# A change to a kernel

A Trainium2 kernel in raw Bass. Each change is traced through the code before it is run; then its result is given, and at the end why.

## The inputs

From the reference program:

~~~python
kernel_name = 'mk_adaln_d1_jaxref_r4_15fa87'
_drawn_inputs = setup_inputs
def setup_inputs(seed: int=0):
    np.random.seed(seed)
    _w = jnp.asarray
    def _L0_attn_setup():
        import jax, jax.numpy as jnp
        import numpy as np
        import math
        B, L, D, H = (32, 128, 1024, 32)
        HD = D // H
        key = jax.random.key(seed)
        ks = jax.random.split(key, 9)
        s = 1.0 / math.sqrt(D)
        return {'x': jax.random.normal(ks[0], (B, L, D), jnp.float32), 'Wq': jax.random.normal(ks[1], (D, D), jnp.float32) * s, 'bq': jax.random.normal(ks[2], (D,), jnp.float32) * s, 'Wk': jax.random.normal(ks[3], (D, D), jnp.float32) * s, 'bk': jax.random.normal(ks[4], (D,), jnp.float32) * s, 'Wv': jax.random.normal(ks[5], (D, D), jnp.float32) * s, 'bv': jax.random.normal(ks[6], (D,), jnp.float32) * s, 'Wo': jax.random.normal(ks[7], (D, D), jnp.float32) * s, 'bo': jax.random.normal(ks[8], (D,), jnp.float32) * s}
    _L0_attn_in = _L0_attn_setup()
    def _L0_ffn_setup():
        import jax, jax.numpy as jnp
        import numpy as np
        LORA_SCALE = 16.0 / jnp.sqrt(16.0)
        TOP_K = 2
        key = jax.random.key(seed)
        k1, k2, k3, k4 = jax.random.split(key, 4)
        B_, S, D, O, E, R = (4, 512, 1024, 1024, 4, 16)
        x = jax.random.normal(k1, (B_, S, D), dtype=jnp.float32)
        router_w = jax.random.normal(k2, (E, D), dtype=jnp.float32) * 0.02
        A = jax.random.normal(k3, (E, R, D), dtype=jnp.float32) * 0.02
        B = jax.random.normal(k4, (O,), dtype=jnp.float32)
        B = jax.random.normal(k4, (E, O, R), dtype=jnp.float32) * 0.02
        return {'x': x, 'router_w': router_w, 'A': A, 'B': B}
    _L0_ffn_in = _L0_ffn_setup()
    _L0_c = _w((lambda *s: np.random.randn(*s).astype(np.float32) * 0.05)(4, 1024))
    _L0_wmod = _w((lambda *s: np.random.randn(*s).astype(np.float32) * 0.05)(1024, 6 * 1024) * 1024 ** (-0.5))
    _d = {'L0_attn_x': _L0_attn_in['x'], 'L0_attn_Wq': _L0_attn_in['Wq'], 'L0_attn_bq': _L0_attn_in['bq'], 'L0_attn_Wk': _L0_attn_in['Wk'], 'L0_attn_bk': _L0_attn_in['bk'], 'L0_attn_Wv': _L0_attn_in['Wv'], 'L0_attn_bv': _L0_attn_in['bv'], 'L0_attn_Wo': _L0_attn_in['Wo'], 'L0_attn_bo': _L0_attn_in['bo'], 'L0_ffn_router_w': _L0_ffn_in['router_w'], 'L0_ffn_A': _L0_ffn_in['A'], 'L0_ffn_B': _L0_ffn_in['B'], 'L0_c': _L0_c, 'L0_wmod': _L0_wmod}
    _x0 = _d['L0_attn_x']
    _d['L0_attn_x'] = jax.random.normal(jax.random.fold_in(jax.random.key(seed), 1), (4, 1024, 1024), dtype=_x0.dtype)
    del _x0
    return _d
def setup_inputs(seed=0):
    import zlib
    import numpy as np
    out = dict(_drawn_inputs(seed))
    spreads = {}
    factors = {'L0_attn_bq': 61.738, 'L0_attn_bk': 64.0, 'L0_attn_bv': 6.779, 'L0_attn_bo': 7.477}
    for name, (base, spread) in spreads.items():
        noise = np.random.default_rng([zlib.crc32(name.encode()), seed]).standard_normal(out[name].shape)
        drawn = base * np.exp(spread * noise) if base else spread * noise
        out[name] = jnp.asarray(drawn.astype(out[name].dtype))
    for name, factor in factors.items():
        out[name] = (out[name] * factor).astype(out[name].dtype)
    return out
~~~

## The kernel

This version passes the check below. Parts that the changes do not touch are left out, as marked.

~~~python
from contextlib import ExitStack
from itertools import zip_longest
import numpy as np
import concourse.bass as bass
from concourse import mybir
F32 = mybir.dt.float32
F32R = mybir.dt.float32r
BF16 = mybir.dt.bfloat16
ALU = mybir.AluOpType
ACT = mybir.ActivationFunctionType
AX = mybir.AxisListType
P = 128
BANK = 512
HEADS = 32
# ... lines 15 to 42 left out
def adaln_block(nc, x, Wq, bq, Wk, bk, Wv, bv, Wo, bo, router_w, lora_a, lora_b, c, wmod, out):
    NB, L, D = x.shape
    KT = D // P
    TT = L // P
    HD = D // HEADS
    HG = P // HD
# ... lines 49 to 51 left out
    QC = L // BANK
    NG = NB * KT
    SCALE = float(HD) ** -0.5
    QK_ROWS = 3 * HD
# ... lines 56 to 60 left out
    qk_split = nc.dram_tensor("qk_split", [NG, 4, P, L], F32).ap()
    v_tok = nc.dram_tensor("v_tok", [NG, P, TT, P], F32).ap()
    att_raw = nc.dram_tensor("att_raw", [NB, KT, P, L], F32).ap()
    att_sum = nc.dram_tensor("att_sum", [NB, KT, HG, L], F32).ap()
    att_inv = nc.dram_tensor("att_inv", [NB, KT, HG, L], F32).ap()
    wo_split = nc.dram_tensor("wo_split", [2, P, KT, D], F32).ap()
    with ExitStack() as top:
        def keep(name, shape, dt=F32):
            return top.enter_context(nc.sbuf_tensor(name, shape, dt))
# ... lines 70 to 79 left out
        slot_1_loaded = top.enter_context(nc.semaphore("slot_1_loaded"))
        first_loaded = [top.enter_context(nc.semaphore(f"first_loaded{i}")) for i in range(2)]
        first_divided, first_hi, first_lo = (top.enter_context(nc.semaphore(f"first_{n}")) for n in ("divided", "hi", "lo"))
        out_stored = [top.enter_context(nc.semaphore(f"out_stored{i}")) for i in range(2)]
        with ExitStack() as early:
            def hold(name, shape, dt=F32):
                return early.enter_context(nc.sbuf_tensor(name, shape, dt))
            CT = BANK // P
# ... lines 88 to 101 left out
            with ExitStack() as weights:
# ... lines 103 to 107 left out
                slot_1_q = nc.alloc_sbuf_tensor_at("slot_1_q", [QK_ROWS + 1, HG, L], F32R, offset=natural_at)
                slot_1_k = nc.alloc_sbuf_tensor_at("slot_1_k", [QK_ROWS + 1, HG, L], F32R, offset=natural_at + 4 * HG * L)
# ... lines 110 to 117 left out
            CW = 2 * P
# ... lines 119 to 123 left out
def prepare(nc, s):
    tally = s["tally"]
    (NB, D, KT, NR, ER, E, R, ident, bias_col, mod1_col, silu_c, down_t, up_t, mod_rows) = (
        s[n] for n in "NB D KT NR ER E R ident bias_col mod1_col silu_c down_t up_t mod_rows".split())
    (xn, x_loaded, w_nat, w_raw, w_hi, w_lo, row_mask, mask_b, ident_b, QC, TT) = (
        s[n] for n in "xn x_loaded w_nat w_raw w_hi w_lo row_mask mask_b ident_b QC TT".split())
    HALF = TT // QC
# ... lines 131 to 134 left out
    with ExitStack() as ctx:
        def sb(name, shape, dt=F32):
            return ctx.enter_context(nc.sbuf_tensor(name, shape, dt))
        def sem(name):
            return ctx.enter_context(nc.semaphore(name))
# ... lines 140 to 149 left out
        ps_w0 = [ctx.enter_context(nc.psum_tensor(f"ps_w0{i}", [P, KT, P], F32)) for i in range(2)]
# ... lines 151 to 203 left out
        def _(pe):
# ... lines 205 to 230 left out
            for j in range(MC):
                pe.wait_ge(rows_ready[j % 2], j // 2 + 1)
                part = slice(32 * j, 32 * j + NB)
# ... lines 234 to 237 left out
        def _(act):
# ... lines 239 to 246 left out
            for j in range(1, MC, 2):
                part = slice(32 * j, 32 * j + NB)
                nc.scalar.activation(rows[part], ps_mod[part], ACT.Copy).then_inc(rows_ready[1], 1)
        @block.vector
        def _(dve):
# ... lines 252 to 276 left out
            for j in range(0, MC, 2):
                part = slice(32 * j, 32 * j + NB)
                nc.vector.tensor_copy(rows[part], ps_mod[part]).then_inc(rows_ready[0], 1)
            dve.wait_ge(small_done, KT + 2)
            src = [ps_w0[v][:, ::KT // 2, 0:NB * KT // 2].rearrange("p a (i b) -> p b a i", b=NB) for v in range(2)]
# ... lines 282 to 284 left out
def project(nc, s):
    tally = s["tally"]
    (xn, slot_q, slot_k, x_loaded, load_x, NB, L, D, HD, KT, TT, HG, QC, NG, QK_ROWS, SHIFT_ROW, ident, bias_col, mod1_col, silu_c, mod_rows, w_cols, qk_split, v_tok) = (
        s[n] for n in "xn slot_q slot_k x_loaded load_x NB L D HD KT TT HG QC NG QK_ROWS SHIFT_ROW ident bias_col mod1_col silu_c mod_rows w_cols qk_split v_tok".split())
    (w_nat, w_raw, w_hi, w_lo, row_mask, mask_b, ident_b, max_low, part_high, max_high, shift, Wo, wo_hi_tile, wo_lo_tile, wo_split) = (
        s[n] for n in "w_nat w_raw w_hi w_lo row_mask mask_b ident_b max_low part_high max_high shift Wo wo_hi_tile wo_lo_tile wo_split".split())
    slot_1_q, slot_1_k, slot_1_loaded = (s[n] for n in "slot_1_q slot_1_k slot_1_loaded".split())
    NH = KT * QC
    HALF = TT // QC
    CT = BANK // P
    LAST = NB - 1
    ORDER = (2, 0, 1)
    UNITS = [(m, ch) for ch in range(QC) for m in range(3)]
    NU = len(UNITS)
# ... lines 299 to 315 left out
    FIRST_ROW = NG - (KT - 2)
    def rows_in(n, u):
        if n < FIRST_ROW:
            return []
        at = NU * (n - FIRST_ROW) + u
        return rows0[at:at + 1] if at < NU * (KT - 2) - 1 else rows0[at:]
    with ExitStack() as ctx:
        def sb(name, shape, dt=F32):
            return ctx.enter_context(nc.sbuf_tensor(name, shape, dt))
        def sem(name):
            return ctx.enter_context(nc.semaphore(name))
# ... lines 327 to 390 left out
        def load_mod(sp, g):
            src = s["wmod"].rearrange("(k p) n -> p k n", p=P)[:, :, MOD0:].rearrange("p k (g n) -> g p k n", n=BANK)
            sp.dma_start(wm[:], src[g]).then_inc(wm_loaded, 16)
# ... lines 394 to 404 left out
        def _(sp):
            def store(n, m):
                done = (q_stored, k_stored)[m - 1]
                sp.wait_ge(unit_free, units_upto(n, m, QC - 1))
                sp.dma_start(qk_split[n, 2 * (m - 1)], qk_hi[:, m - 1].bitcast(F32)).then_inc(done, 16)
                sp.dma_start(qk_split[n, 2 * (m - 1) + 1], qk_lo[:, m - 1].bitcast(F32)).then_inc(done, 16)
            def load_slot():
                for at, part in ((0, 0), (1, 1), (2, 0)):
# ... lines 413 to 421 stand in the diff
            for n in range(NG):
                b, g = divmod(n, KT)
# ... lines 424 to 431 left out
                if n == NG - 1:
                    sp.wait_ge(w_lo_done, 3 * (NG - 1))
# ... lines 434 to 440 stand in the diff
                    load_natural(sp, 2, n + 1)
                if KT - 1 <= n < NG - 1:
# ... lines 443 to 460 left out
                    sp.wait_ge(mod_done, g + 1)
                    load_mod(sp, g + 1)
# ... lines 463 to 470 stand in the diff
                sp.dma_start(dst, rows[32 * j:32 * j + NB]).then_inc(rows_stored, 16)
            store(NG - 1, 2)
# ... lines 473 to 484 left out
        def _(pool):
            def rsqrt(tile):
                pool.wait_ge(var_ready, tile - TT + 1)
                nc.gpsimd.tensor_tensor(rstd[:], mean_var[:, 1:2], minus_half[:], ALU.pow).then_inc(rstd_ready, 1)
            def weights_lo(n, m):
                pool.wait_ge(w_hi_done, 3 * (n - 1) + m + 1)
                nc.gpsimd.tensor_tensor(w_lo[:, m], w_raw[:, m], w_hi[:, m].bitcast(F32), ALU.subtract).then_inc(w_lo_done, 1)
            def split_lo(b, i):
                half, k = divmod(i, KT)
                pool.wait_ge(h_hi_done, NH * b + i + 1)
                cols = slice(half * BANK, (half + 1) * BANK)
                nc.gpsimd.tensor_tensor(h_lo[:, k, cols], h_full[:, (NH * b + i) % 3], h_hi[:, k, cols].bitcast(F32), ALU.subtract).then_inc(h_lo_done, 1)
            nc.gpsimd.memset(minus_half[:], -0.5).then_inc(const_set, 1)
            pool.wait_ge(const_set, 1)
            for i in range(KT):
                split_lo(0, i)
                if i == KT - 1:
                    nc.gpsimd.tensor_tensor(w_lo[:, 2], w_raw[:, 2], w_hi[:, 2].bitcast(F32), ALU.subtract).then_inc(third_lo, 1)
                    pool.wait_ge(first_chain, 4 * HALF)
                    nc.gpsimd.tensor_tensor(first_rstd[:], first_mv[:, :, 1], minus_half[:].to_broadcast([P, HALF]), ALU.pow).then_inc(first_rsqrt, 1)
# ... lines 505 to 522 left out
        def _(act):
            def split_hi(n, u):
                m, ch = UNITS[u]
                if m == 0:
                    return
                if ch == 0 and n > 0:
                    act.wait_ge((q_stored, k_stored)[m - 1], 32 * n)
                act.wait_ge(unit_done, units_upto(n, m, ch))
                bias = bias_col[:, ORDER[m] * KT + n % KT:ORDER[m] * KT + n % KT + 1]
                nc.scalar.activation(qk_hi[:, m - 1, ch * BANK:(ch + 1) * BANK], ps_u[u % 2][:], ACT.Identity, bias=bias, scale=1.0).then_inc(hi_done, 1)
# ... lines 533 to 585 left out
        def _(dve):
            def layernorm(tile, t):
                chain = Chain(dve, dve_chain, tally, (tile - TT) * 3)
                src = xn[:, t]
# ... lines 590 to 605 left out
            def evict(n, u):
                m, ch = UNITS[u]
                at = ORDER[m] * KT + n % KT
# ... lines 609 to 614 left out
                else:
                    dve.wait_ge(hi_done, halves_upto(n, m, ch))
                    part = slice(ch * BANK, (ch + 1) * BANK)
# ... lines 618 to 624 left out
            def max_row(use):
# ... lines 626 to 628 left out
                part = slice(hs[0], hs[-1] + 1)
# ... lines 630 to 666 left out
            for n in range(NG):
                b, g = divmod(n, KT)
                for u in range(NU):
                    if u == 3 and b == LAST:
                        wait_apart(dve, mod_done, g + 1, tally)
                        for j in range(SEG):
                            part = slice(32 * j, 32 * j + NB)
# ... lines 674 to 690 left out
        def _(pe):
# ... lines 692 to 770 left out
            def turn_max(use):
                pe.wait_ge(max_ready, 1)
                pe.wait_ge(row_free, place[use] - 1)
                nc.tensor.transpose(ps_h[place[use] % 2][0:HG * CT, 0:P], max_high[:], ident[:]).then_inc(row_done, 1)
# ... lines 775 to 793 left out
def attend(nc, s):
    tally = s["tally"]
    (L, KT, TT, HD, HG, QC, NG, SCALE, QK_ROWS, SHIFT_ROW, ident, qk_split, v_tok, att_raw, att_sum) = (
        s[n] for n in "L KT TT HD HG QC NG SCALE QK_ROWS SHIFT_ROW ident qk_split v_tok att_raw att_sum".split())
    (slot_q, slot_k, row_mask, mask_b, ident_b, max_low, part_high, max_high, shift, NB, D, mod_rows, gate_rows, att_inv, wo_split, wo_hi, wo_lo, wo_ready, att_stored, sums_stored) = (
        s[n] for n in "slot_q slot_k row_mask mask_b ident_b max_low part_high max_high shift NB D mod_rows gate_rows att_inv wo_split wo_hi wo_lo wo_ready att_stored sums_stored".split())
    (at_hi_0, at_lo_0, first_loaded, first_divided, first_hi, first_lo, CW, second, third, slot_1_q, slot_1_k, slot_1_loaded) = (
        s[n] for n in "at_hi_0 at_lo_0 first_loaded first_divided first_hi first_lo CW second third slot_1_q slot_1_k slot_1_loaded".split())
    SLOTS = 3
    CT = BANK // P
    steps = [(ch, j) for ch in reversed(range(QC)) for j in range((ch + 1) * CT)]
    NSTEP = len(steps)
    PAIRS = NSTEP // 2
    LONG = (QC * CT)
# ... lines 808 to 818 stand in the diff
    SHARES = ((2, 1, 1, 1, 1), (2, 2, 2, 2, 1), (2, 1, 2, 2, 1), (2, 1, 2, 1, 1), (2, 1, 2, 2, 1), (1, 1, 1, 1, 0))
    PLACES = 5
    FIRST_SHARE = ((1, 1, 1, 1, 1),) + ((2, 2, 2, 1, 1),) * (PAIRS - 1)
    def strewn(t):
        out = [("row", t) + u for u in low[EARLY:]]
        ahead = [("row", t + 1) + u for u in high + low[:EARLY]] if t + 1 < NG else []
# ... lines 825 to 827 left out
        out += ahead[:LAG] + turn_low + ahead[LAG:len(high) + LAG]
        return out + ([("turn", t + 1, 1)] + ahead[len(high) + LAG:] if ahead else [])
# ... lines 830 to 851 left out
    with ExitStack() as ctx:
        def sb(name, shape, dt=F32):
            return ctx.enter_context(nc.sbuf_tensor(name, shape, dt))
        def sem(name):
            return ctx.enter_context(nc.semaphore(name))
# ... lines 857 to 863 left out
        HALF = KT // 2
# ... lines 865 to 881 left out
        masked, weighed, o_done, o_copied = sem("masked"), sem("weighed"), sem("o_done"), sem("o_copied")
        added_up, sum_done, sum_copied = sem("added_up"), sem("sum_done"), sem("sum_copied")
        low_added = sem("low_added")
        gate_loaded, gate_bounded, gate_stored = sem("gate_loaded"), sem("gate_bounded"), sem("gate_stored")
# ... lines 886 to 894 left out
        def masked_upto(t, k):
            return MASKS * t + k - FIRST + 1
# ... lines 897 to 901 left out
        def load_v(eng, t):
            eng.dma_start(v_sb[t % SLOTS][:], v_tok[t]).then_inc(qkv_loaded[t % SLOTS], 16)
        def load(eng, t):
            slot, done = t % SLOTS, qkv_loaded[t % SLOTS]
            for at, part in ((0, 0), (1, 1), (2, 0)):
                eng.dma_start(q_st[slot][at * HD:(at + 1) * HD].bitcast(F32), qk_split[t, part].rearrange("(h d) n -> d h n", d=HD)).then_inc(done, 16)
            for at, part in ((0, 2), (1, 2), (2, 3)):
                eng.dma_start(k_st[slot][at * HD:(at + 1) * HD].bitcast(F32), qk_split[t, part].rearrange("(h d) n -> d h n", d=HD)).then_inc(done, 16)
            load_v(eng, t)
        @block.sync
        def _(sp):
            def load_shift(t, ch):
                sp.wait_ge(shift_ready[ch], t + 1 - ch)
                for h in range(HG):
                    dst = q_st[t % SLOTS][SHIFT_ROW:SHIFT_ROW + 1, h, ch * BANK:(ch + 1) * BANK].bitcast(F32)
                    sp.dma_start(dst, shift[ch][h * CT:(h + 1) * CT, :].bitcast(F32)).then_inc(shift_loaded[ch], 16)
            def store_att(t, ch):
                sp.wait_ge(o_copied, 2 * t + 2 - ch)
                sp.dma_start(att_raw[t // KT, t % KT, :, ch * BANK:(ch + 1) * BANK], att[:, ch]).then_inc(att_stored[ch], 16)
            def store_sums(t, ch):
                sp.wait_ge(sum_copied, sums_upto["sum", t, ch])
# ... lines 923 to 934 stand in the diff
                load_shift(t, 0)
                for n, (at, b, half) in enumerate(INVERSES):
                    if t == at:
# ... lines 938 to 942 left out
                    if t == at + 1:
                        sp.wait_ge(inverse_ready, n + 1)
                        sp.dma_start(by_partition(att_inv, b, half), inverse[:]).then_inc(inverse_stored, 16)
# ... lines 946 to 951 left out
                if t == 0:
                    sp.wait_ge(gate_bounded, 5)
# ... lines 954 to 960 left out
        def _(pool):
# ... lines 962 to 966 left out
            def mask(t, k):
# ... lines 968 to 971 left out
                nc.gpsimd.affine_select(out=own, in_=own, compare_op=ALU.is_ge, fill=0.0, base=0,
                                        pattern=[[0, HG], [1, P]], channel_multiplier=-1).then_inc(masked, 1)
            def add(t, k):
                total, off = added, offset(k)
                if k < FIRST:
                    pool.wait_ge(exp_done, 2 * (NSTEP * t + k + 1))
# ... lines 978 to 983 stand in the diff
                    so_far = prob[:, buffer_of(t, 0)]
                else:
                    pool.wait_ge(added_up, ADDS * t + k - 1)
                    so_far = total[:, :, off:]
                nc.gpsimd.tensor_tensor(total[:, :, off:], so_far, prob[:, buffer_of(t, k), :, off:], ALU.add).then_inc(added_up, 1)
            for t in range(NG):
                add(t, 1)
                add(t, 2)
                mask(t, 4)
                add(t, 3)
                mask(t, 5)
                mask(t, 6)
                add(t, 4)
# ... lines 997 to 1007 stand in the diff
                act.wait_ge(o_done, 2 * t + 2 - ch)
                if t > 0:
# ... lines 1010 to 1016 left out
            def exponents(t, k):
                off = offset(k)
                before = NSTEP * t + k - PBUF
                if before >= 0:
                    act.wait_ge(weighed, before + 1)
                    kb = before % NSTEP
                    if kb <= ADDS:
                        act.wait_ge(added_up, ADDS * (before // NSTEP) + max(kb, 1))
                    else:
                        act.wait_ge(sum_done, sums_upto["sum", before // NSTEP, kb < LONG])
# ... lines 1027 to 1029 left out
            for t in range(NG):
                if t > 0:
                    copy_o(t - 1, 1)
                for k in range(NSTEP):
# ... lines 1034 to 1045 left out
                    if k == 4 and t >= NG - 2:
                        act.wait_ge(weighed, NSTEP * t)
                        part = t - NG + 2
                        if part == 0:
                            act.wait_ge(inverse_stored, 16 * len(INVERSES))
                            act.dma_start(first_raw, att_raw[0].rearrange("g p n -> p g n")[:, 0:HALF, 0:CW]).then_inc(first_loaded[0], 16)
                        else:
                            for h in range(HG):
                                src = att_inv[0, 0:HALF, h, 0:CW].unsqueeze(0).to_broadcast([HD, HALF, CW])
# ... lines 1055 to 1063 left out
        def _(dve):
            def max_row(use):
# ... lines 1066 to 1068 left out
                if len(hs) == 2:
                    part = slice(hs[0], hs[0] + 2)
# ... lines 1071 to 1076 left out
                if ch == i // CT:
                    wait_apart(dve, row_done, rows_upto[use], tally)
                    nc.vector.tensor_tensor_reduce(bank[:, 0:width], bank[:, 0:width], row_mask[:, BANK - width:BANK], 1.0, MASKED,
                                                   ALU.add, ALU.max, dst).then_inc(row_free, 1)
# ... lines 1081 to 1087 left out
            def max_shift(use):
# ... lines 1089 to 1092 left out
                nc.vector.tensor_scalar(shift[ch][:], bank_of(use)[0:HG * CT, 0:P], -1.0, None, ALU.mult).then_inc(row_free, 1)
                dve.wait_ge(row_free, rows_upto[use])
                dve.sem_inc(shift_ready[ch], 1)
            def add_low(t, i):
# ... lines 1097 to 1102 left out
                dve.wait_ge(masked, masked_upto(t, k))
                cols = slice(offset(k), BANK)
                so_far = prob[:, buffer_of(t, LONG), :, cols] if i == 0 else low_total[:, :, cols]
                nc.vector.tensor_tensor(low_total[:, :, cols], so_far, prob[:, buffer_of(t, k), :, cols], ALU.add).then_inc(low_added, 1)
            def gate_bounds():
                chain = Chain(dve, gate_bounded, tally)
                dve.wait_ge(gate_loaded, 16 * 2 * NB)
                chain.link(nc.vector.tensor_scalar(gate_sign, gate_in, 0.0, 2.0, ALU.is_ge, ALU.mult))
                chain.link(nc.vector.tensor_scalar(gate_mag, gate_in, -1.0, None, ALU.mult))
                chain.link(nc.vector.tensor_tensor(gate_mag, gate_in, gate_mag, ALU.max))
                chain.link(nc.vector.tensor_scalar(gate_mag, gate_mag, 0.25, None, ALU.max))
                nc.vector.scalar_tensor_tensor(gate_in, gate_sign, -1.0, gate_mag, ALU.add, ALU.mult).then_inc(gate_bounded, 1)
            def invert(n):
                dve.wait_ge(inverse_loaded, 16 * (n + 1))
                nc.vector.reciprocal(inverse[:], inverse[:]).then_inc(inverse_ready, 1)
            for t in range(NG):
                for n, (at, _, _) in enumerate(INVERSES):
# ... lines 1120 to 1126 stand in the diff
                    else:
                        max_row(use)
                        if use[2:] == high[-1]:
# ... lines 1130 to 1135 left out
            dve.wait_ge(first_loaded[0], 16 * (1 + HG))
            nc.vector.tensor_tensor(first_raw, first_raw, first_inv, ALU.mult).then_inc(first_divided, 1)
            dve.wait_ge(first_hi, 1)
            nc.vector.tensor_tensor(at_lo_0[:, 0:HALF], first_raw, at_hi_0[:, 0:HALF].bitcast(F32), ALU.subtract).then_inc(first_lo, 1)
# ... lines 1140 to 1142 left out
        def _(pe):
# ... lines 1144 to 1150 left out
            def row(use):
# ... lines 1152 to 1155 left out
                if use[2:] == high[0]:
                    if t == 1:
                        pe.wait_ge(slot_1_loaded, 16 * 6)
# ... lines 1159 to 1190 left out
            def weigh(t, k):
# ... lines 1192 to 1199 left out
                else:
                    pe.wait_ge(masked, masked_upto(t, k))
                ch, j = steps[k]
                off, end = offset(k), j == (ch + 1) * CT - 1
                for h in range(HG):
                    part = slice(h * HD, (h + 1) * HD)
# ... lines 1206 to 1210 left out
            def sum_low(t):
                use = ("sum", t, 0)
                bank_free(use)
                pe.wait_ge(masked, masked_upto(t, LONG))
                pe.wait_ge(low_added, LOW_ADDS * (t + 1))
                for total, cols in ((low_total[:], slice(P, BANK)), (prob[:, buffer_of(t, LONG)], slice(0, P))):
                    for h in range(HG):
                        last = nc.tensor.matmul(bank_of(use)[h * HD:(h + 1) * HD, cols], ones[:], total[:, h, cols], start=cols.start > 0, stop=cols.start == 0)
                last.then_inc(sum_done, 1)
# ... lines 1220 to 1229 stand in the diff
                last.then_inc(sum_done, 1)
            def rest(t, p, half):
                if p >= HOPS:
                    weigh(t, 2 * (p - HOPS) + half)
                elif t > 0 and (p, half) == (0, 0):
                    weigh(t - 1, LONG)
                    weigh(t - 1, LONG + 1)
                elif t > 0 and (p, half) == (0, 1):
                    sum_high(t - 1)
                elif t > 0 and (p, half) == (1, 1):
                    weigh(t - 1, LONG + 2)
                    weigh(t - 1, LONG + 3)
# ... lines 1242 to 1263 left out
def finish(nc, s):
    tally = s["tally"]
    (x, out, bo, NB, L, D, KT, E, R, ER, NR, ident, down_t, up_t, mod_rows, gate_rows, att_raw, att_sum, att_inv, HD, HG) = (
        s[n] for n in "x out bo NB L D KT E R ER NR ident down_t up_t mod_rows gate_rows att_raw att_sum att_inv HD HG".split())
    (wo_hi, wo_lo, wo_ready, att_stored, sums_stored, out_stored, shared, second) = (
        s[n] for n in "wo_hi wo_lo wo_ready att_stored sums_stored out_stored shared second".split())
    (at_hi_0, at_lo_0, first_loaded, first_divided, first_hi, first_lo, CW, third) = (
        s[n] for n in "at_hi_0 at_lo_0 first_loaded first_divided first_hi first_lo CW third".split())
    T = 2
    assert CW == T * P
    CPB = L // CW
    NC = NB * CPB
# ... lines 1276 to 1282 left out
    with ExitStack() as ctx:
        def sb(name, shape, dt=F32):
            return ctx.enter_context(nc.sbuf_tensor(name, shape, dt))
        def sem(name):
            return ctx.enter_context(nc.semaphore(name))
# ... lines 1288 to 1293 left out
        at_raw = sb("at_raw", [P, KT, CW])
# ... lines 1295 to 1302 left out
        at_hi = [at_hi_0, sb("at_hi_1", [P, KT, CW], F32R)]
        at_lo = [at_lo_0, sb("at_lo_1", [P, KT, CW], F32R)]
        at_inv = sb("at_inv", [P, KT, CW])
# ... lines 1306 to 1338 left out
        at_loaded, at_divided = sem("at_loaded"), sem("at_divided")
        at_hi_done, at_lo_done = sem("at_hi_done"), sem("at_lo_done")
# ... lines 1341 to 1349 left out
        assert len(out_stored) == T
        block = ctx.enter_context(nc.Block())
        def batch_of(n):
            return n // CPB
        def tokens(a, n, t):
# ... lines 1355 to 1361 stand in the diff
            for h in heads:
                src = att_inv[0, REST, h, columns(0)].unsqueeze(0).to_broadcast([HD, KT // 2, CW])
                eng.dma_start(at_inv[h * HD:(h + 1) * HD, REST], src).then_inc(first_loaded[1], 16)
        def load_mod2(eng, b):
            eng.dma_start(mod2_in[b * 2 * KT:(b + 1) * 2 * KT, :], mod_rows[b, 3 * D:5 * D].rearrange("(r p) -> r p", p=P)).then_inc(mod_loaded, 16)
        def load_gates(eng, b):
            eng.dma_start(gates_bc[:, b % 2], gate_rows[b, 0:1].to_broadcast([P, D])).then_inc(gates_loaded, 16)
            if b > 0:
                eng.wait_ge(up_scaled_done, b)
# ... lines 1371 to 1385 stand in the diff
            def by_partition(a, b):
                return a[b].rearrange("g h n -> (g h n)").rearrange("(p n) -> p n", p=P)
            load_rest(sp, range(0, HG, 2))
            for b in range(0, NB, 2):
# ... lines 1390 to 1407 stand in the diff
                    for a in range(T):
# ... lines 1409 to 1416 stand in the diff
                    if n + 2 < NC:
                        load_res(n + 2)
                if n % CPB == 0 and n + CPB < NC:
                    load_gates(sp, batch_of(n) + 1)
        @block.gpsimd
        def _(pool):
# ... lines 1423 to 1426 left out
                                    pattern=[[1, E], [-1, E]], channel_multiplier=0).then_inc(const_ready, 1)
            pool.wait_ge(const_ready, 3)
# ... lines 1429 to 1443 stand in the diff
                if n + 1 < NC:
                    for a in range(T):
                        rsqrt(n + 1, a)
# ... lines 1447 to 1457 stand in the diff
            load_gates(act, 0)
            act.wait_ge(first_divided, 2)
            nc.scalar.copy(at_hi[0][:, REST], at_raw[:, REST]).then_inc(first_hi, 1)
# ... lines 1461 to 1469 stand in the diff
                        act.wait_ge(down_done, n)
                    act.wait_ge(turned, TG * n + q + 1)
                    for j in range(KP):
                        k = q * KP + j
                        nc.scalar.activation(h2t[:, k], ps_t[q % TB][:, j * CW:(j + 1) * CW], ACT.Identity,
                                             bias=cols[:, batch_of(n), 0, k:k + 1], scale=cols[:, batch_of(n), 1, k:k + 1]).then_inc(h2_ready, 1)
                if n + 2 < NC:
                    split_hi(n + 2)
                if n % CPB == CPB - 1 and n + 1 < NC:
                    up_head(batch_of(n + 1))
                act.wait_ge(logit_ready, n + 1)
# ... lines 1481 to 1489 stand in the diff
                y, r = ps_y[u % 2], res[n % RES][:, a, cols]
                if u == 0:
                    dve.wait_ge(gates_loaded, 16 * (batch_of(n) + 1))
                dve.wait_ge(y_done, UN * n + u + 1)
                nc.vector.tensor_tensor(y, y, bo_bc[:, cols], ALU.add).then_inc(y_biased, 1)
                dve.wait_ge(y_biased, UN * n + u + 1)
                chain.link(nc.vector.tensor_tensor(y, y, gates_bc[:, batch_of(n) % 2, cols], ALU.mult))
                if u == 0:
                    dve.wait_ge(res_loaded[n % RES], 16 * (n // RES + 1))
                nc.vector.tensor_tensor(r, y, r, ALU.add).then_inc(y_free, 1)
            def layernorm(n, a, between=None):
# ... lines 1501 to 1508 left out
                dve.wait_ge(rstd_ready, T * n + a + 1)
                nc.vector.tensor_scalar(xn[:, a], r[:, a], mean_var[:, a, 0:1], rstd[:, a:a + 1], ALU.subtract, ALU.mult).then_inc(xn_ready, 1)
            def gates(n):
# ... lines 1512 to 1517 left out
                nc.vector.tensor_tensor(logit[:], lg, top1[:].unsqueeze(2).to_broadcast([P, T, E]), ALU.subtract).then_inc(logit_ready, 1)
# ... lines 1519 to 1530 left out
                nc.vector.tensor_tensor(mid[:].rearrange("p t (e r) -> p t e r", e=E), lora, share, ALU.mult).then_inc(mid_whole, 1)
                nc.vector.tensor_tensor(mid_s[:, :, 0].rearrange("p t (e r) -> p t e r", e=E), lora, share, ALU.mult).then_inc(mid_whole, 1)
                dve.wait_ge(mid_whole, 2 * (n + 1))
                nc.vector.tensor_tensor(mid_s[:, :, 1], mid[:], mid_s[:, :, 0].bitcast(F32), ALU.subtract).then_inc(mid_ready, 1)
            def keep_mid(n):
                dve.wait_ge(mid_turned, n + 1)
                nc.vector.tensor_copy(mid_t[:], ps_l[:, CW:CW + CW]).then_inc(mid_t_ready, 1)
            def scale_up(b):
                dve.wait_ge(mlp_loaded, 16 * (b + 1))
                nc.vector.tensor_tensor(up_scaled[:], up_t[:], mlp_bc[:], ALU.mult).then_inc(up_scaled_done, 1)
            def up_rest(b):
                dve.wait_ge(up_hi_done, b + 1)
                nc.vector.tensor_tensor(up_lo[b % 2][0:ER], up_scaled[0:ER], up_hi[b % 2][0:ER].bitcast(F32), ALU.subtract).then_inc(up_lo_done, 1)
            def experts(n, units):
                for u in units:
                    a, hv = divmod(u, HV)
                    r = res[n % RES][:, a, hv * BANK:(hv + 1) * BANK]
                    dve.wait_ge(d_done, UN * n + u + 1)
                    nc.vector.tensor_tensor(r, ps_d[u % 2], r, ALU.add).then_inc(out_ready, 1)
            dve.wait_ge(first_loaded[1], 16 * (1 + HG))
# ... lines 1551 to 1568 stand in the diff
            layernorm(0, 1)
            dve.wait_ge(sums_loaded, 16)
            nc.vector.reciprocal(inv[:], inv[:]).then_inc(inv_ready, 1)
            up_rest(0)
            for n in range(NC):
                ahead = n + 1 < NC
                fresh = ahead and batch_of(n + 1) > batch_of(n)
                if n > 0:
                    experts(n - 1, range(HV))
                if n + 2 < NC:
                    divide(n + 2)
                if fresh:
                    scale_up(batch_of(n + 1))
# ... lines 1582 to 1587 left out
                if ahead:
# ... lines 1589 to 1591 left out
                if ahead:
# ... lines 1593 to 1597 left out
            experts(NC - 1, range(UN))
        @block.tensor
        def _(pe):
# ... lines 1601 to 1607 stand in the diff
                for g in part:
                    for j, (h, w) in enumerate(((at_hi, wo_hi), (at_lo, wo_hi), (at_hi, wo_lo))):
                        last = nc.tensor.matmul(ps_y[u % 2], h[n % 2][:, g, tok], w[:, g, cols], start=g == 0 and j == 0, stop=g == KT - 1 and j == 2)
                if g == KT - 1:
                    last.then_inc(y_done, 1)
            def turn(n):
                pe.wait_ge(xn_ready, T * (n + 1))
                for q in range(TG):
                    if q == TB:
                        pe.wait_ge(h2_ready, KT * n + KP)
                    for j in range(KP):
                        for a in range(T):
# ... lines 1620 to 1633 left out
            def go_up(n, units):
                pe.wait_ge(mid_t_ready, n + 1)
                if n % CPB == 0:
                    pe.wait_ge(up_lo_done, batch_of(n) + 1)
                    pe.wait_ge(const_ready, 5)
                for u in units:
# ... lines 1640 to 1644 left out
                    nc.tensor.matmul(ps_d[u % 2], mid_t[:, tok], up_lo[batch_of(n) % 2][:, cols], start=False, stop=True).then_inc(d_done, 1)
            for part in wo_ready:
                pe.wait_ge(part, 16)
            for i in range(2):
                pe.wait_ge(first_lo, i + 1)
                for u in range(HV):
                    project(0, u, range(i * KT // 2, (i + 1) * KT // 2))
            pe.wait_ge(mod_loaded, 16 * NB)
            nc.tensor.transpose(ps_l[:, 0:2 * KT * NB], mod2_in[:], ident[0:2 * KT * NB, 0:2 * KT * NB]).then_inc(mod_turned, 1)
            for u in range(HV, UN):
                project(0, u)
            for n in range(NC):
                ahead = n + 1 < NC
                if ahead:
# ... lines 1659 to 1670 stand in the diff
                    project(n + 1, 2)
                    project(n + 1, 3)
# ... lines 1673 to 1689 left out
~~~

## The check

Each version is built for the chip and then run in the instruction-level simulator with its race detector on. The run must end, and the outputs must be finite and agree with the reference within bounds. A version can fail by a data race, a semaphore race, a deadlock, NaN or inf, wrong values, a read of memory that it has not written, or a refusal by the build. The simulator fills memory that was never written with NaN and refuses most reads of bytes that still belong to an earlier tile.

## Change 1, to the kernel above

~~~diff
--- before.py
+++ after.py
@@ -413,9 +413,9 @@
                     sp.dma_start(slot_q[at * HD:(at + 1) * HD].bitcast(F32), qk_split[0, part].rearrange("(h d) n -> d h n", d=HD)).then_inc(slot_loaded, 16)
                 for at, part in ((0, 2), (1, 2), (2, 3)):
                     sp.dma_start(slot_k[at * HD:(at + 1) * HD].bitcast(F32), qk_split[0, part].rearrange("(h d) n -> d h n", d=HD)).then_inc(slot_loaded, 16)
-            def load_slot_1(slot, parts):
-                for at, part in parts:
-                    sp.dma_start(slot[at * HD:(at + 1) * HD].bitcast(F32), qk_split[1, part].rearrange("(h d) n -> d h n", d=HD)).then_inc(slot_1_loaded, 16)
+            def load_slot_1():
+                for at, part in ((0, 0), (1, 1), (2, 0)):
+                    sp.dma_start(slot_1_q[at * HD:(at + 1) * HD].bitcast(F32), qk_split[1, part].rearrange("(h d) n -> d h n", d=HD)).then_inc(slot_1_loaded, 16)
             for m in range(3):
                 load_natural(sp, m, 1)
                 keep(sp, m, 0)
@@ -434,7 +434,7 @@
                     sp.wait_ge(wo_stored, 32 * KT)
                     sp.wait_ge(q_stored, 64)
                     sp.wait_ge(k_stored, 64)
-                    load_slot_1(slot_1_q, ((0, 0), (1, 1), (2, 0)))
+                    load_slot_1()
                 if 0 < n < KT:
                     keep(sp, 2, n)
                 if 0 < n < KT - 1:
@@ -463,8 +463,6 @@
                 store(n, 1)
                 sp.wait_ge(v_copied, QC * (n + 1))
                 sp.dma_start(v_tok[n], v_out[:]).then_inc(v_stored, 16)
-                if n == NG - 1:
-                    load_slot_1(slot_1_k, ((0, 2), (1, 2), (2, 3)))
             sp.wait_ge(rows_ready, SEG * KT)
             for j in range(SEG):
                 dst = mod_rows[:, MOD0:].rearrange("b (g j n) -> j b g n", j=SEG, n=P)[j]
@@ -808,11 +806,11 @@
     PBUF = 8
     RB = 3
     ADDS = LONG - 3
+    LAST_ADDS = FIRST = LONG - CT
     LOW_ADDS = CT - 1
     LOW_AT = (1, 3, 5)
     HOPS = 2
     MASKS = QC * CT
-    FIRST = LONG - CT
     assert QC == 2 and steps[LONG][1] == 0 and steps[FIRST][1] == CT
     high, low, EARLY = row_plan(TT, CT, QC, HG)
     LAG = 3
@@ -923,12 +921,14 @@
                 sp.dma_start(att_sum[t // KT, t % KT, :, ch * BANK:(ch + 1) * BANK], sums[::HD, ch]).then_inc(sums_stored[ch], 16)
             def by_partition(a, b, half):
                 return a[b].rearrange("g h n -> (g h n)").rearrange("(p n) -> p n", p=P)[:, half * P:(half + 1) * P]
-            load_v(sp, 0)
-            load_v(sp, 1)
             for b in range(NB):
                 for i, v in enumerate((2, 5)):
                     rows = slice((b * 2 + i) * KT, (b * 2 + i + 1) * KT)
                     sp.dma_start(sums[rows, 0, 0:P], mod_rows[b, v * D:(v + 1) * D].rearrange("(r p) -> r p", p=P)).then_inc(gate_loaded, 16)
+            for at, part in ((0, 2), (1, 2), (2, 3)):
+                sp.dma_start(slot_1_k[at * HD:(at + 1) * HD].bitcast(F32), qk_split[1, part].rearrange("(h d) n -> d h n", d=HD)).then_inc(slot_1_loaded, 16)
+            load_v(sp, 0)
+            load_v(sp, 1)
             for t in range(NG):
                 if t > 0:
                     store_att(t - 1, 1)
@@ -978,6 +978,8 @@
                 else:
                     pool.wait_ge(masked, masked_upto(t, k))
                 if k == 1:
+                    if t == 0:
+                        pool.wait_ge(gate_bounded, 5)
                     if t > 0:
                         pool.wait_ge(sum_done, sums_upto["sum", t - 1, 1])
                         pool.wait_ge(low_added, LOW_ADDS * t)
@@ -997,11 +999,10 @@
                 mask(t, 7)
                 mask(t, 8)
                 if t < NG - 1:
-                    add(t, 5)
+                    add(t, ADDS)
                 mask(t, 9)
                 mask(t, 10)
                 mask(t, 11)
-            add(NG - 1, 5)
         @block.scalar
         def _(act):
             def copy_o(t, ch):
@@ -1120,7 +1121,7 @@
                     if t == at + 1:
                         invert(n)
                 for n, use in enumerate(strewn(t)):
-                    if t == 0 and n == 14:
+                    if t == 0 and n == 8:
                         gate_bounds()
                     if use[0] == "turn":
                         max_shift(use)
@@ -1220,10 +1221,12 @@
             def sum_high(t):
                 use = ("sum", t, 1)
                 bank_free(use)
-                pe.wait_ge(added_up, ADDS * (t + 1))
+                adds = ADDS if t < NG - 1 else LAST_ADDS
+                pe.wait_ge(added_up, ADDS * t + adds)
+                pe.wait_ge(masked, masked_upto(t, LONG - 1))
                 for h in range(HG):
                     nc.tensor.matmul(bank_of(use)[h * HD:(h + 1) * HD, :], ones[:], added[:, h], start=True, stop=False)
-                for k in range(ADDS + 1, LONG):
+                for k in range(adds + 1, LONG):
                     off = offset(k)
                     for h in range(HG):
                         last = nc.tensor.matmul(bank_of(use)[h * HD:(h + 1) * HD, off:], ones[:], prob[:, buffer_of(t, k), h, off:], start=False, stop=k == LONG - 1)
@@ -1355,7 +1358,9 @@
             return a[n // CPB, (n % CPB) * CW + t * P:(n % CPB) * CW + (t + 1) * P, :]
         def columns(n):
             return slice((n % CPB) * CW, (n % CPB + 1) * CW)
-        REST = slice(KT // 2, KT)
+        FRONT, REST, WHOLE = slice(0, KT // 2), slice(KT // 2, KT), slice(0, KT)
+        def parts_upto(n, part=WHOLE):
+            return n + 1 if part is not FRONT else n
         def load_rest(eng, heads):
             if heads[0] == 0:
                 eng.dma_start(at_raw[:, REST], att_raw[0].rearrange("g p n -> p g n")[:, REST, columns(0)]).then_inc(first_loaded[1], 16)
@@ -1371,15 +1376,11 @@
             eng.dma_start(mlp_bc[:], gate_rows[b, 1:2].to_broadcast([P, D])).then_inc(mlp_loaded, 16)
         @block.sync
         def _(sp):
-            def load_raw(n):
-                sp.dma_start(at_raw[:], att_raw[batch_of(n)].rearrange("g p n -> p g n")[:, :, columns(n)]).then_inc(at_loaded, 16)
-            def load_inv(n):
+            def load_at(n, part, loaded=at_loaded):
+                sp.dma_start(at_raw[:, part], att_raw[batch_of(n)].rearrange("g p n -> p g n")[:, part, columns(n)]).then_inc(loaded, 16)
                 for h in range(HG):
-                    src = att_inv[batch_of(n), :, h, columns(n)].unsqueeze(0).to_broadcast([HD, KT, CW])
-                    sp.dma_start(at_inv[h * HD:(h + 1) * HD], src).then_inc(at_loaded, 16)
-            def load_at(n):
-                load_raw(n)
-                load_inv(n)
+                    src = att_inv[batch_of(n), part, h, columns(n)].unsqueeze(0).to_broadcast([HD, part.stop - part.start, CW])
+                    sp.dma_start(at_inv[h * HD:(h + 1) * HD, part], src).then_inc(loaded, 16)
             def load_res(n):
                 src = x[batch_of(n), columns(n), :].rearrange("(t p) d -> p t d", p=P)
                 sp.dma_start(res[n % RES][:], src).then_inc(res_loaded[n % RES], 16)
@@ -1390,18 +1391,19 @@
                 load_mod2(sp, b)
             load_res(0)
             sp.dma_start(bo_bc[:], bo.rearrange("(o d) -> o d", o=1).to_broadcast([P, D])).then_inc(bc_loaded, 16)
+            load_at(1, FRONT, first_loaded[0])
             for ch in range(L // BANK):
                 sp.wait_ge(att_stored[ch], 16 * NB * KT)
                 sp.wait_ge(sums_stored[ch], 16 * NB * KT)
             sp.dma_start(inv[:], by_partition(att_sum, NB - 1)).then_inc(sums_loaded, 16)
             sp.wait_ge(first_lo, 2)
-            load_at(1)
+            load_at(1, REST)
             load_res(1)
             load_res(2)
+            sp.wait_ge(at_lo_done, parts_upto(1))
+            load_at(2, WHOLE)
             sp.wait_ge(inv_ready, 1)
             sp.dma_start(by_partition(att_inv, NB - 1), inv[:]).then_inc(inv_stored, 16)
-            sp.wait_ge(at_lo_done, 1)
-            load_at(2)
             sp.wait_ge(inv_stored, 16)
             for n in range(NC + 1):
                 if n > 0:
@@ -1409,8 +1411,8 @@
                         sp.wait_ge(out_ready, UN * (n - 1) + HV * (a + 1))
                         sp.dma_start(tokens(out, n - 1, a), res[(n - 1) % RES][:, a]).then_inc(out_stored[a], 16)
                 if n + 3 < NC:
-                    sp.wait_ge(at_lo_done, n + 2)
-                    load_at(n + 3)
+                    sp.wait_ge(at_lo_done, parts_upto(n + 2))
+                    load_at(n + 3, WHOLE)
                 if n > 0:
                     for a in range(T):
                         sp.wait_ge(out_stored[a], 16 * n)
@@ -1429,15 +1431,16 @@
             for i in range(2):
                 nc.gpsimd.memset(up_lo[i][ER:2 * ER].bitcast(F32), 0.0).then_inc(const_ready, 1)
             pool.wait_ge(const_ready, 5)
-            def split_lo(n):
-                pool.wait_ge(at_hi_done, n)
-                nc.gpsimd.tensor_tensor(at_lo[n % 2][:], at_raw[:], at_hi[n % 2][:].bitcast(F32), ALU.subtract).then_inc(at_lo_done, 1)
+            def split_lo(n, part=WHOLE):
+                pool.wait_ge(at_hi_done, parts_upto(n, part))
+                nc.gpsimd.tensor_tensor(at_lo[n % 2][:, part], at_raw[:, part], at_hi[n % 2][:, part].bitcast(F32), ALU.subtract).then_inc(at_lo_done, 1)
             def rsqrt(n, a):
                 pool.wait_ge(var_ready, T * n + a + 1)
                 nc.gpsimd.tensor_tensor(rstd[:, a:a + 1], mean_var[:, a, 1:2], minus_half[:], ALU.pow).then_inc(rstd_ready, 1)
-            split_lo(1)
-            for a in range(T):
-                rsqrt(0, a)
+            split_lo(1, FRONT)
+            rsqrt(0, 0)
+            split_lo(1, REST)
+            rsqrt(0, 1)
             for n in range(NC):
                 if n + 2 < NC:
                     split_lo(n + 2)
@@ -1447,11 +1450,11 @@
         @block.scalar
         def _(act):
             cols = mod2_col[:].rearrange("p (b v k) -> p b v k", b=NB, v=2)
-            def split_hi(n):
+            def split_hi(n, part=WHOLE):
                 if n > 1:
                     act.wait_ge(y_done, UN * (n - 1))
-                act.wait_ge(at_divided, n)
-                nc.scalar.copy(at_hi[n % 2][:], at_raw[:]).then_inc(at_hi_done, 1)
+                act.wait_ge(at_divided, parts_upto(n, part))
+                nc.scalar.copy(at_hi[n % 2][:, part], at_raw[:, part]).then_inc(at_hi_done, 1)
             load_rest(act, range(1, HG, 2))
             for b in range(1, NB, 2):
                 load_mod2(act, b)
@@ -1461,9 +1464,10 @@
             def up_head(b):
                 act.wait_ge(up_scaled_done, b + 1)
                 nc.scalar.copy(up_hi[b % 2][:], up_scaled[:]).then_inc(up_hi_done, 1)
-            split_hi(1)
+            split_hi(1, FRONT)
+            split_hi(1, REST)
+            up_head(0)
             act.wait_ge(mod_ready, 2)
-            up_head(0)
             for n in range(NC):
                 for q in range(TG):
                     if q == 0 and n > 0:
@@ -1481,9 +1485,12 @@
                 nc.scalar.activation(expo[:], logit[:], ACT.Exp).then_inc(exp_ready, 1)
         @block.vector
         def _(dve):
-            def divide(n):
-                dve.wait_ge(at_loaded, 16 * (1 + HG) * n)
-                nc.vector.tensor_tensor(at_raw[:], at_raw[:], at_inv[:], ALU.mult).then_inc(at_divided, 1)
+            def divide(n, part=WHOLE):
+                if part is FRONT:
+                    dve.wait_ge(first_loaded[0], 16 * (1 + HG) * 2)
+                else:
+                    dve.wait_ge(at_loaded, 16 * (1 + HG) * n)
+                nc.vector.tensor_tensor(at_raw[:, part], at_raw[:, part], at_inv[:, part], ALU.mult).then_inc(at_divided, 1)
             def residual(n, u):
                 a, hv = divmod(u, HV)
                 cols = slice(hv * BANK, (hv + 1) * BANK)
@@ -1551,18 +1558,19 @@
             nc.vector.tensor_tensor(at_raw[:, REST], at_raw[:, REST], at_inv[:, REST], ALU.mult).then_inc(first_divided, 1)
             dve.wait_ge(first_hi, 2)
             nc.vector.tensor_tensor(at_lo[0][:, REST], at_raw[:, REST], at_hi[0][:, REST].bitcast(F32), ALU.subtract).then_inc(first_lo, 1)
+            divide(1, FRONT)
             chain = Chain(dve, dve_chain, tally)
             dve.wait_ge(bc_loaded, 16)
             dve.wait_ge(const_ready, 3)
             residual(0, 0)
             residual(0, 1)
-            divide(1)
             dve.wait_ge(mod_turned, 1)
             src = ps_l[:, 0:2 * KT * NB].rearrange("p (b v k) -> p b v k", b=NB, v=2)
             col = mod2_col[:].rearrange("p (b v k) -> p b v k", b=NB, v=2)
             nc.vector.tensor_copy(col[:, :, 0], src[:, :, 0]).then_inc(mod_ready, 1)
             nc.vector.tensor_scalar_add(col[:, :, 1], src[:, :, 1], 1.0).then_inc(mod_ready, 1)
             layernorm(0, 0)
+            divide(1, REST)
             scale_up(0)
             residual(0, 2)
             residual(0, 3)
@@ -1601,7 +1609,7 @@
             def project(n, u, part=range(KT)):
                 a, hv = divmod(u, HV)
                 if u == 0 and n > 0:
-                    pe.wait_ge(at_lo_done, n)
+                    pe.wait_ge(at_lo_done, parts_upto(n))
                 if UN * n + u > 1:
                     pe.wait_ge(y_free, UN * n + u - 1)
                 tok, cols = slice(a * P, (a + 1) * P), slice(hv * BANK, (hv + 1) * BANK)
@@ -1659,12 +1667,10 @@
                     project(n + 1, 0)
                 if n > 0:
                     go_up(n - 1, range(HV))
-                else:
-                    project(n + 1, 1)
                 turn(n)
                 if n > 0:
                     go_up(n - 1, range(HV, UN))
-                if ahead and n > 0:
+                if ahead:
                     project(n + 1, 1)
                 go_down(n)
                 if ahead:
~~~

### Trace

**Step 1. Hunks in order.**
- project `sp`: `load_slot_1` becomes q-only; the `slot_1_k` load at `n == NG - 1` is removed.
- attend constants: `LAST_ADDS = FIRST = LONG - CT`.
- attend `sp`: gate loads come first, then three `slot_1_k` loads on `slot_1_loaded`, then `load_v` 0 and 1.
- pool: `add(0, 1)` waits `gate_bounded` 5; the tail `add(NG-1, 5)` is dropped.
- vector: `gate_bounds()` moves from item 14 to item 8.
- `sum_high`: variable number of adds, new `masked` wait.
- finish: `FRONT/REST/WHOLE`, `parts_upto`; `load_at`, `divide`, `split_hi` and `split_lo` take a part; chunk 1 is handled in two parts; `first_loaded[0]` is reused.
- finish orders: `load_at(2)` before the `inv` store, `up_head(0)` before `mod_ready`, `project(1, 1)` after `turn(0)`.

Sizes: NB 4, KT 8, TT 8, HG 4, QC 2, NG 32, CT 4, LONG 8, NSTEP 12, ADDS 5, FIRST 4, MASKS 8.

**Step 2. slot_1.** Does `pe.wait_ge(slot_1_loaded, 16 * 6)` still cover everything? Three q DMAs in project and three k DMAs in attend give 96, and only the full total meets it. The q-side wait `k_stored, 64` in project covers both k parts of n=0 and n=1, so `qk_split[1]` parts 2 and 3 have landed. The destination is rows 0 to 95 at the same fixed address, which already had to survive into attend. The three new DMAs wait on nothing, so `row` for t=1 cannot block them. Whether lines 473 to 484 use the semaphore is not visible.

**Step 3. Gate wait on pool.** Could it form a cycle? Pool `add(0,1)` needs `gate_bounded` 5. The vector engine reaches it after 8 strewn items, which need tensor-engine rows. `FIRST_SHARE` gives 5 items in pair 0 and 8 in pair 1, so item 7 is issued in pair 1. The first `weigh(0, 0)` is at p=2 (`HOPS` 2), and the first weigh needing a mask is k=4, at p=4. Exponents wait on `weighed`/`added_up` only from k=8 (`PBUF` 8). Nothing before item 8 therefore needs pool adds. `gate_loaded` needs 128 from eight DMAs now first on `sp`. The chain closes without a cycle. Five increments (four links and the final one) make 5 the terminal value. Where `gate_sign` and `gate_mag` lie is left out; earlier execution plus the added wait only lengthens the gap before later writers.

**Step 4. Adds count.** Pool does 5 adds for t=0..30 and 4 for t=31, total 159. Who waits for more? `sum_high(31)`: `adds` = 4, wait 5·31+4 = 159. `sum_high(0)`: 5; middle t=15: 80. Exponents at t=31, k=8..11: `before` is 12·31+0..3, wait 155+max(kb,1), at most 158. `add(31,4)` waits 158 for its predecessor. All are reachable. The count at t=31 stays aligned because the short trip is the last.

**Step 5. Coverage of the sum.** At t=31 `added` holds k=0..4 and the matmuls cover 5, 6, 7: eight tiles, each once. The first matmul spans all 512 columns with `start=True`, later ones accumulate on `off:`, and k=7 stops. Are tiles 5 to 7 ready? `masked_upto(31,7)` = 248+4 = 252, and masks run 4,5,6,7 in order, so 252 means mask 7 is complete. Would buffer 5 be overwritten? It is reused 8 steps later, at k=13, which does not exist for the last t. For t<31 the range stays 6..7.

**Step 6. finish counts.** at_divided: (1,FRONT) gives 1, (1,REST) 2, chunk 2 gives 3, chunk n gives n+1. `parts_upto(1, FRONT)` = 1, `parts_upto(1, REST)` = 2, `parts_upto(n)` = n+1. The same holds for `at_hi_done` and `at_lo_done`. Project(1,0) waits 2; project(15,0) waits 16, the last value. `load_at(3)` waits `parts_upto(2)` = 3, after `split_lo(2)`. `at_loaded`: REST of chunk 1 brings 80, chunk 2 160, and `divide(n)` waits 80n. `load_at(2)` is issued only after `at_lo_done` 2, which implies the 80 was consumed, so no two loads mix.

**Step 7. Early FRONT load of chunk 1.** `first_loaded[0]`: attend adds 80, waited by the vector engine there; finish adds 80, and `divide(1, FRONT)` waits 160. Are the bytes free? Chunk 0's front used `first_raw` in attend; in finish only `at_raw[:, REST]` and `at_inv[..., REST]` hold chunk 0. FRONT is disjoint. Is the source stored? This load stands before the `att_stored` waits. It reads batch 0, columns 256:512. `load_rest`, at the block's start, already reads batch 0 of `att_raw` and `att_inv`. For `att_inv`, the scalar engine waits `inverse_stored, 16 * len(INVERSES)` in attend, which covers every stored inverse. For `att_raw`, the producing stores are t=0..3. `inverse_stored` alone does not name them, and the wait in `copy_o` (1010 to 1016) is left out. Its `if t > 0:` guard stands where `att[:, ch]`, which the previous store reads, gets reused; 28 later tiles rewrite that buffer. No printed line shows a missing order.

**Step 8. REST of chunk 1.** `sp.wait_ge(first_lo, 2)` follows the vector read of `at_raw[:, REST]`, itself behind `first_hi` 2, so all readers of that half are finished. The source is behind the full `att_stored` waits.

**Step 9. Startup cycle?** Vector: divide FRONT, residuals 0 and 1, col copies, `layernorm(0,0)`, divide REST. Pool: lo FRONT (hi 1, divided 1), `rsqrt(0,0)`, lo REST, `rsqrt(0,1)`. `layernorm(0,0)` needs only the first rsqrt, placed before lo REST. Had lo REST stood first, it would lock. Then scalar hi REST needs divided 2, pool lo REST needs hi 2, and `layernorm(0,1)` gets its rstd. `up_head(0)` needs `up_scaled_done` 1 from `scale_up(0)`, ahead of `up_rest(0)`. `mod_ready` was raised earlier. `sp` waits `at_lo_done` 2 without needing `inv`; then `inv_ready` arrives. No cycle.

**Step 10. Tensor order.** At n=0: project(1,0), `turn(0)`, project(1,1). `turn(0)` needs `xn_ready` 2 and `h2_ready`, neither fed by project(1,1). Project(1,1) needs `y_free` 4, raised by `residual(0,3)`. This is the order n>0 already had; the last trip has `ahead` false. Scalar `split_hi(2)` waits `y_done` 4, already issued.

**Step 11. Operands.** Parts keep [128, 4, 256] on both sides; DMA shapes are [32, 4, 256] for FRONT and [32, 8, 256] for WHOLE. Pool touches SBUF only, as the Trainium skill's PSUM page requires. No new allocation appears.

**Step 12. Weighing.** No fault is reached. The riskiest access is the front load of chunk 1 before `att_stored`, read only behind `first_loaded[0]` 160 and sharing its batch 0 source with `load_rest`. The forecast is a pass, with some doubt left in the unprinted waits.

Verdict before the run: it passes the check (chance of passing: 86 in 100).

### Result

The version passed the check.

## Why change 1 passed

A near version failed with a semaphore race:

~~~text
SemaphoreRace: DVE (I-27210) waits for semaphore $225 at_loaded >= 80, which can be met by SP (I-26570) (incremented it to 16), SP (I-26571) (incremented it to 32), SP (I-26572) (incremented it to 48), SP (I-26573) (incremented it to 64), SP (I-26574) (incremented it to 80) and also by SP (I-26581) (incremented it to 96), SP (I-26582) (incremented it to 112), SP (I-26583) (incremented it to 128), SP (I-26584) (incremented it to 144), SP (I-26585) (incremented it to 160): on hardware the wait may pass after either.
~~~

From that version to this one:

~~~diff
--- before.py
+++ after.py
@@ -1377,9 +1377,9 @@
         @block.sync
         def _(sp):
-            def load_at(n, part):
-                sp.dma_start(at_raw[:, part], att_raw[batch_of(n)].rearrange("g p n -> p g n")[:, part, columns(n)]).then_inc(at_loaded, 16)
+            def load_at(n, part, loaded=at_loaded):
+                sp.dma_start(at_raw[:, part], att_raw[batch_of(n)].rearrange("g p n -> p g n")[:, part, columns(n)]).then_inc(loaded, 16)
                 for h in range(HG):
                     src = att_inv[batch_of(n), part, h, columns(n)].unsqueeze(0).to_broadcast([HD, part.stop - part.start, CW])
-                    sp.dma_start(at_inv[h * HD:(h + 1) * HD, part], src).then_inc(at_loaded, 16)
+                    sp.dma_start(at_inv[h * HD:(h + 1) * HD, part], src).then_inc(loaded, 16)
             def load_res(n):
                 src = x[batch_of(n), columns(n), :].rearrange("(t p) d -> p t d", p=P)
@@ -1392,5 +1392,5 @@
             load_res(0)
             sp.dma_start(bo_bc[:], bo.rearrange("(o d) -> o d", o=1).to_broadcast([P, D])).then_inc(bc_loaded, 16)
-            load_at(1, FRONT)
+            load_at(1, FRONT, first_loaded[0])
             for ch in range(L // BANK):
                 sp.wait_ge(att_stored[ch], 16 * NB * KT)
@@ -1487,5 +1487,8 @@
         def _(dve):
             def divide(n, part=WHOLE):
-                dve.wait_ge(at_loaded, 16 * (1 + HG) * parts_upto(n, part))
+                if part is FRONT:
+                    dve.wait_ge(first_loaded[0], 16 * (1 + HG) * 2)
+                else:
+                    dve.wait_ge(at_loaded, 16 * (1 + HG) * n)
                 nc.vector.tensor_tensor(at_raw[:, part], at_raw[:, part], at_inv[:, part], ALU.mult).then_inc(at_divided, 1)
             def residual(n, u):
~~~

The easiest place to break was the split load of chunk 1. `sp` issues the FRONT half, and its last wait before the REST half is `sp.wait_ge(first_lo, 2)`. The vector engine raises that count before it reaches `divide(1, FRONT)`, so both halves can be in flight before FRONT is consumed.

In the near version both halves incremented `at_loaded`. The message shows it: the wait `at_loaded >= 80` could be met by the five increments to 80 and also by the five from 96 to 160, likely FRONT and then REST. The rule comes from the message, and the Trainium skill's DMA page agrees: two DMAs in flight on one semaphore can fill each other's count, so slots in flight together that are waited for apart each need their own.

The passing version has `load_at(1, FRONT, first_loaded[0])`, waited by `dve.wait_ge(first_loaded[0], 16 * (1 + HG) * 2)`. Attend's 80 was already waited there; FRONT's 80 makes 160. `at_loaded` then carries only REST (80) and whole chunks, matched by `16 * (1 + HG) * n`. `load_at(2, WHOLE)` stands behind `sp.wait_ge(at_lo_done, parts_upto(1))`, which is 2 and follows the consumption of REST, so those groups never overlap.

On a chip. No chip run of this version is shown, and a pass in the simulator leaves that open.

The trace in hindsight. The forecast was right. Steps 6 and 7 decided it: 80 per group on `at_loaded`, with `load_at(2)` behind `at_lo_done` 2, and 160 on `first_loaded[0]`. The recounts hold: 159 adds, masks at 252, `parts_upto(15)` = 16, `y_free` 4. Step 12 ranked the early read of `att_raw` as riskiest, while the near version's run shows that the shared load counter was the fragile place; the trace never asked whether FRONT and REST could be in flight together, though its counts close that case. Step 7 rested partly on the left-out lines of `copy_o`, and step 2 left lines 473 to 484 open; the pass settles both doubts for the simulator only.

To carry over. When one load is split into two that can both be in flight before the first is consumed, check that each half increments its own semaphore, or that one wait counts both halves, or that the second half's increments are ordered after the wait on the first or after the first half's increments. Recount every later threshold on both semaphores, including increments left by an earlier stage.
